# A change to a kernel

A Trainium2 kernel in raw Bass. Each change is traced through the code before it is run; then its result is given, and at the end why.

## The inputs

From the reference program:

~~~python
kernel_name = 'mk_vit_tower_cls_d1_tok_img1024_r4_28602a'
~~~

The reference program's inputs, by name, type and shape:

~~~text
x: float32 [8, 512, 256, 4]
cls_tok: float32 [1, 1, 256]
L0_tok_weight: float32 [256, 4]
L0_tok_weighted_sum: float32 [256, 256]
L0_attn_WQ: float32 [256, 256]
L0_attn_WK: float32 [256, 256]
L0_attn_WV: float32 [256, 256]
L0_attn_WO: float32 [256, 256]
L0_ffn_router_w: float32 [256, 8]
L0_ffn_router_b: float32 [8]
L0_ffn_w1: float32 [8, 256, 64]
L0_ffn_w2: float32 [8, 64, 1024]
L0_ffn_lin2_w: float32 [1024, 256]
L0_ffn_lin2_b: float32 [256]
~~~

## The kernel

This version passes the check below. Parts that the changes do not touch are left out, as marked.

~~~python
from contextlib import ExitStack
import concourse.bass as bass
from concourse import mybir
ALU = mybir.AluOpType
ACT = mybir.ActivationFunctionType
AX_X = mybir.AxisListType.X
F32 = mybir.dt.float32
BF16 = mybir.dt.bfloat16
P = 128
B, S, IN, DD = 8, 512, 256, 4
D, NH, DK = 256, 16, 16
NE, RK, F = 8, 64, 1024
NT = S // P
KX = IN * DD // P
HT = D // P
NC = NE * RK // P
NF = F // P
# ... lines 18 to 22 left out
STACK = DK * len(Q_PART)
MAX_UNITS = [(qt, h, n) for qt, n in ((0, 4), (1, 2), (2, 1), (3, 1)) for h in range(0, NH, n)]
EXP_UNITS = [[(j, 1) for j in range(4)], [(j, 1) for j in range(4)], [(0, 2), (2, 2)], [(0, 4)]]
N_EXP = 4 * sum(len(u) for u in EXP_UNITS)
S_CLS, S_MAX, S_MT, S_EXP = 0, 1, 1 + len(MAX_UNITS), 2 + len(MAX_UNITS)
S_USES = S_EXP + N_EXP
MAX_FROM = 1
SLOTS = 3
# ... lines 31 to 62 stand in the diff
BODY_USES = len(BODY_ORDER)
assert BODY_USES % SLOTS == 0 and S_USES % SLOTS == 0
OFFSET = {"pro": {u: n for n, u in enumerate(PRO_ORDER)},
          "body": {u: n + len(PRO_ORDER) for n, u in enumerate(BODY_ORDER)},
          "last": {u: n + len(PRO_ORDER) for n, u in enumerate(LAST_ORDER)},
# ... lines 68 to 72 left out
def first(b):
    return isinstance(b, int) and b == 0
# ... lines 75 to 83 left out
class Steps:
    def __init__(self, eng, sem):
        self.eng, self.sem, self.base, self.n = eng, sem, 0, 0
    def __call__(self, ins):
        self.n += 1
        ins.then_inc(self.sem, 1)
# ... lines 90 to 96 left out
def build(nc, x, cls_tok, weight, wsum, WQ, WK, WV, WO, rw, rb, w1, w2, lw, lb, out):
    ctx = ExitStack()
    with ctx:
        def sb(name, shape, dt=F32):
            return ctx.enter_context(nc.sbuf_tensor(name, shape, dt))
        def sem(name):
            return ctx.enter_context(nc.semaphore(name))
        bank = [ctx.enter_context(nc.psum_tensor(f"bank{i}", [P, 512], F32)) for i in range(8)]
        scratch = nc.dram_tensor("qk_parts", (3, 4 * P, S), BF16, kind="Internal").ap()
        ident = sb("ident", [P, P])
# ... lines 107 to 116 left out
        wtok = sb("wtok", [P, KX, D])
        wq = sb("wq", [P, HT, 2 * D])
        wv = sb("wv", [P, HT, D])
        wo = sb("wo", [P, HT, D])
        rw_sb = sb("rw_sb", [P, HT, NE])
        rb_sb = sb("rb_sb", [P, NE])
        w1_sb = sb("w1_sb", [P, HT, NE * RK])
# ... lines 124 to 130 left out
        xT = sb("xT", [P, 4, 4 * P])
        hn = sb("hn", [P, NT, D])
        hc = sb("hc", [P, NT, D])
        x1 = sb("x1", [P, NT, D])
        x1b = sb("x1b", [P, NT, D])
        z = sb("z", [P, NT, D])
        zT = sb("zT", [P, HT, S])
        aT = sb("aT", [P, HT, S])
        stats = sb("stats", [P, NT, 6])
# ... lines 140 to 143 left out
        parts = sb("parts", [P, 3, 4, S], BF16)
        qs = sb("qs", [P, NH, S], BF16)
        ks = sb("ks", [P, NH, S], BF16)
        va = sb("va", [P, NT, NH, 2 * DK])
# ... lines 148 to 151 left out
        mT = sb("mT", [P, S], BF16)
        pcls = sb("pcls", [P, NT, NH])
        ocls = sb("ocls", [P, NT, NH, DK + 1])
        pt = sb("pt", [P, 2, 4, S])
        ot = sb("ot", [P, 2, S])
# ... lines 157 to 162 stand in the diff
        cmp1 = sb("cmp1", [P, NT, NE, NE])
        cmp2 = sb("cmp2", [P, NT, NE, NE])
        rank = sb("rank", [P, NT, NE])
        mw = sb("mw", [P, NT, NE])
        tm = sb("tm", [P, 2, NE * RK])
        tT = sb("tT", [P, NC, S])
        g = sb("g", [P, 3, S])
# ... lines 170 to 173 left out
        rest = tm
# ... lines 175 to 187 left out
        z_ready = sem("z_ready")
        first_ready, second_ready, third_ready = sem("first_ready"), sem("second_ready"), sem("third_ready")
# ... lines 190 to 207 left out
        def written(eng, part, name, b):
            ps, full, free, k = d_at(part, name, b)
            eng.wait_ge(full, k + 1)
            return ps, free
        def taken(eng, part, name, b):
            ps, full, free, k = d_at(part, name, b)
            eng.wait_ge(free, k + 1)
# ... lines 215 to 218 left out
        def score_taken(eng, n, b):
            ps, full, free, k = s_at(n, b)
            eng.wait_ge(free, k + 1)
        block = ctx.enter_context(nc.Block())
        @block.sync
        def _(sp):
# ... lines 225 to 230 left out
            def stack(b):
                wait(sp, scr_r, 2 * len(Q_PART) * 16 * b)
                for p, ready in enumerate((first_ready, second_ready, third_ready)):
                    sp.wait_ge(ready, 4 * b + 4)
                    sp.dma_start(scratch[p].rearrange("(a r) t -> r a t", r=P), parts[:, p, :, :]).then_inc(scr_w, 16)
# ... lines 236 to 249 left out
            sp.dma_start(hc[:, 0, :], cls_tok[0].broadcast_to([P, D])).then_inc(cls_in, 16)
            load_x(0, 0)
            load_x(0, 1)
            sp.dma_start(wq[:, :, 0:D], WQ.rearrange("(k p) n -> p k n", p=P)).then_inc(attn_w, 16)
            sp.dma_start(wq[:, :, D:2 * D], WK.rearrange("(k p) n -> p k n", p=P)).then_inc(attn_w, 16)
            sp.dma_start(wv[:, :, :], WV.rearrange("(k p) n -> p k n", p=P)).then_inc(attn_w, 16)
            sp.dma_start(wo[:, :, :], WO.rearrange("(k p) n -> p k n", p=P)).then_inc(attn_w, 16)
            sp.dma_start(rw_sb[:, :, :], rw.rearrange("(k p) n -> p k n", p=P)).then_inc(ffn_in, 16)
            sp.dma_start(rb_sb[:, :], rb.rearrange("(a n) -> a n", a=1).broadcast_to([P, NE])).then_inc(ffn_in, 16)
            for k in range(HT):
                sp.dma_start(w1_sb[:, k, :].rearrange("p (e r) -> p e r", r=RK),
                             w1[:, k * P:(k + 1) * P, :].rearrange("e p r -> p e r")).then_inc(ffn_in, 16)
            sp.dma_start(bias[:, :], lb.rearrange("(a n) -> a n", a=1).broadcast_to([P, D])).then_inc(last_bias, 16)
# ... lines 263 to 287 left out
        def _(pool):
# ... lines 289 to 327 left out
            def third_parts(b, tiles):
                for j in tiles:
                    pool.wait_ge(second_ready, 4 * b + j + 1)
                    if j == 0:
                        wait(pool, scr_w, 48 * b)
                    G.tensor_tensor(parts[:, 2, j, :], rest[:, j % 2, :], parts[:, 1, j, :], ALU.subtract).then_inc(third_ready, 1)
            def cls_values(b):
                pool.wait_ge(pcls_ready, b + 1)
                if first(b):
                    pool.wait_ge(vcls_ready, 2)
                wait(pool, num_ready, 4 * b)
                G.tensor_tensor(ocls[:, :, :, :],
                                pcls[:, :, :].rearrange("p t (h a) -> p t h a", a=1).broadcast_to([P, NT, NH, DK + 1]),
# ... lines 341 to 347 stand in the diff
                G.tensor_tensor(x1b[:, 0:tiles, :], x1[:, 0:tiles, :],
                                bias[:, :].rearrange("p (a d) -> p a d", a=1).broadcast_to([P, tiles, D]),
                                ALU.add).then_inc(x1b_ready, 1)
            rsqrt(0, 1)
            rsqrt(1, NT)
# ... lines 353 to 370 left out
        def _(act):
            A = nc.scalar
            def copy(part, name, b, dst, src):
                ps, free = written(act, part, name, b)
                A.activation(dst, src(ps), ACT.Copy).then_inc(free, 1)
            def first_part(part, b, nb, i):
                if i == 0:
                    wait(act, scr_w, 48 * nb)
                ps, free = written(act, part, ("qk", i), b)
# ... lines 380 to 413 stand in the diff
                        wait(act, lin_full, b)
                    else:
                        act.wait_ge(g_used, (NF - 1) * b + f - 2)
                    ps, free = written(act, part, ("w2", f), b)
                    A.activation(g[:, f % 3, 0:n], ps[:, 0:n], ACT.Gelu).then_inc(free, 1)
            def exps(b, c):
# ... lines 420 to 423 left out
                    wait(act, pv_used, (CHUNKS - 4) * b + (NT - 1) * q + kt + 1)
                n = S - P * (c % NT)
                for u, j, w in units_of(c):
                    ps, free = scored(act, u, b)
                    A.activation(pt[:, c % 2, j:j + w, 0:n], ps[:, 0:w * n].rearrange("p (h n) -> p h n", h=w),
# ... lines 429 to 435 stand in the diff
                gelus(part, b, n)
                act.wait_ge(cs_ready, b + 1)
                wait(act, ocls_ready, b)
                A.activation(pcls[:, :, :], cs[:, :, :], ACT.Exp, scale=DK ** -0.5).then_inc(pcls_ready, 1)
# ... lines 440 to 457 left out
        def _(dve):
            V = nc.vector
            step = Steps(dve, dve_step)
            def layer_norm(n, src, tiles, meanwhile=None):
                even, odd = stats[:, 0:tiles, 0:3], stats[:, 0:tiles, 3:6]
                mean, dif, var = mv[:, 0, 0:tiles], mv[:, 1, 0:tiles], mv[:, 2, 0:tiles]
                V.tensor_tensor(mean, even[:, :, 1], odd[:, :, 1], ALU.add)
                V.tensor_tensor(dif, even[:, :, 1], odd[:, :, 1], ALU.subtract)
                step(V.tensor_tensor(var, even[:, :, 2], odd[:, :, 2], ALU.add))
                V.tensor_scalar(mean, mean, 0.5, None, ALU.mult)
                V.tensor_scalar(var, var, 1.0 / D, EPS, ALU.mult, ALU.add)
                step(V.scalar_tensor_tensor(out=dif, in0=dif, scalar=0.25, in1=dif, op0=ALU.mult, op1=ALU.mult))
                V.tensor_tensor(veps[:, 0:tiles], var, dif, ALU.add).then_inc(var_ready, 1)
                if meanwhile:
                    meanwhile()
                dve.wait_ge(rstd_ready, n + 1)
                for t in range(tiles):
                    ins = V.tensor_scalar(z[:, t, :], src[:, t, :], mv[:, 0, t:t + 1], rstd[:, t:t + 1], ALU.subtract, ALU.mult)
                ins.then_inc(z_ready, 1)
            def copy(part, name, b, dst, src):
                ps, free = written(dve, part, name, b)
                V.tensor_copy(dst, src(ps)).then_inc(free, 1)
            def take_x(part, b, t, half):
                copy(part, ("xt", t, half), b, xT[:, 2 * (t % 2) + half, :], lambda ps: ps[:, :])
            def take_h(part, b, t):
                if part != "pro" and t == 0:
                    dve.wait_ge(hc_ready, b + 1)
                copy(part, ("tok", t), b, hn[:, t, :], lambda ps: ps[:, 0:D])
                taken(dve, part, ("tok", t), b)
                step(V.bn_stats(stats[:, t, :], hn[:, t, :]))
            def split(part, b, nb, j):
                dve.wait_ge(first_ready, 4 * nb + j + 1)
# ... lines 490 to 497 stand in the diff
            def normalise(part, b, q):
                if q == 0:
                    dve.wait_ge(ocls_ready, b + 1)
                ps, free = written(dve, part, ("bt", q), b)
                group = ps[:, :].rearrange("p (t h d) -> p t h d", t=NT, h=4)
                wait(dve, at_ready, 4 * b + q)
                V.tensor_tensor(num[:, :, :, :], group[:, :, :, 0:DK + 1], ocls[:, :, 4 * q:4 * q + 4, :], ALU.add).then_inc(free, 1)
                taken(dve, part, ("bt", q), b)
                V.reciprocal(rden[:, :, :], num[:, :, :, DK]).then_inc(num_ready, 1)
                dve.wait_ge(num_ready, 4 * b + q + 1)
                o = at[:, :, 4 * DK * q:4 * DK * (q + 1)].rearrange("p t (h d) -> p t h d", h=4)
                r = rden[:, :, :].rearrange("p t (h a) -> p t h a", a=1).broadcast_to([P, NT, 4, DK])
# ... lines 510 to 516 stand in the diff
                bias_lg = rb_sb[:, :].rearrange("p (a e) -> p a e", a=1).broadcast_to([P, tiles, NE])
                if first(j):
                    dve.wait_ge(ffn_in, 64)
                step(V.tensor_tensor(own_lg, logits, bias_lg, ALU.add))
                step(V.tensor_reduce(lmax[:, 0:tiles], own_lg, AX_X, ALU.max))
                V.tensor_tensor(own_lg, own_lg, over_experts(lmax), ALU.subtract).then_inc(free, 1)
# ... lines 523 to 533 left out
                step(V.tensor_tensor(eq, eq, low, ALU.mult))
                step(V.tensor_tensor(gt, gt, eq, ALU.add))
                step(V.tensor_reduce(rank[:, 0:tiles, :], gt, AX_X, ALU.add))
                step(V.scalar_tensor_tensor(out=mw[:, 0:tiles, :], in0=rank[:, 0:tiles, :], scalar=2.0,
# ... lines 538 to 563 stand in the diff
                if new:
                    dve.wait_ge(third_ready, 4 * j + 4)
                router(part, b, j, tiles)
                for t in range(tiles):
                    if t >= 2:
                        written(dve, part, ("tt", t - 2), b)
                    ps, free = written(dve, part, ("w1", t), b)
                    V.tensor_tensor(tm[:, t % 2, :].rearrange("p (e r) -> p e r", r=RK), ps[:, :].rearrange("p (e r) -> p e r", r=RK),
                                    mw[:, t, :].rearrange("p (e a) -> p e a", a=1).broadcast_to([P, NE, RK]), ALU.mult).then_inc(free, 1)
            def finish(b, tiles):
                dve.wait_ge(lin_full, b + 1)
                dve.wait_ge(x1b_ready, b + 1)
                for t in range(tiles):
                    V.tensor_tensor(x1b[:, t, :], bank[3 + t // 2][:, D * (t % 2):D * (t % 2 + 1)], x1b[:, t, :], ALU.add).then_inc(out_ready, 1)
            def maxima(b):
                ps, free = scored(dve, S_CLS, b)
                wait(dve, pcls_ready, b)
                V.tensor_copy(cs[:, :, :], ps[:, 0:NT * NH].rearrange("p (t h) -> p t h", h=NH)).then_inc(free, 1)
                for i, (qt, h, w) in enumerate(MAX_UNITS):
                    n = P * (qt + 1)
                    ps, free = scored(dve, S_MAX + i, b)
                    V.tensor_reduce(top[:, qt, h:h + w], ps[:, 0:w * n].rearrange("p (h n) -> p h n", h=w), AX_X, ALU.max).then_inc(free, 1)
# ... lines 586 to 594 left out
            def max_rows(b):
                ps, free = scored(dve, S_MT, b)
                V.tensor_copy(mT[STACK:P, :], ps[STACK:P, :]).then_inc(free, 1)
                score_taken(dve, S_MT, b)
                for q in range(4):
                    V.tensor_copy(qs[STACK:P, 4 * q:4 * q + 4, :],
                                  mT[STACK:P, :].rearrange("p (a t) -> p a t", a=1).broadcast_to([P - STACK, 4, S])).then_inc(qs_max, 1)
            def turn(part, b, tiles, new=True):
                maxima(b)
                max_rows(b)
# ... lines 605 to 629 stand in the diff
            V.tensor_copy(ks[STACK:P, :, :], select[STACK:P, :].rearrange("p (h a) -> p h a", a=1).broadcast_to([P - STACK, NH, S])).then_inc(stack_set, 1)
            taken(dve, "pro", ("wrep",), 0)
            for k in range(KX):
                ps, free = written(dve, "pro", ("wtok", k), 0)
                V.tensor_tensor(wtok[:, k, :], ps[:, 0:D], wrep, ALU.mult).then_inc(free, 1)
            taken(dve, "pro", ("ck",), 0)
            for ht in range(HT):
                ins = V.tensor_scalar(kblk[:, ht, :], headmask[:, ht, :], kc[:, ht:ht + 1], None, ALU.mult)
            ins.then_inc(kblk_ready, 1)
            taken(dve, "pro", ("cv",), 0)
            V.tensor_copy(at[:, 0, :].rearrange("p (h d) -> p h d", d=DK), vcls[:, :, 0:DK]).then_inc(vcls_ready, 1)
            for t in range(NT):
                take_x("pro", 0, t, 0)
# ... lines 643 to 648 stand in the diff
            per = step.n - before
            with dve.Fori(1, B - 1) as b:
                step.loop(b - 1, per)
                turn("body", b, NT)
# ... lines 653 to 656 left out
        def _(pe):
            T = nc.tensor
            def d_bank(part, name, b):
                ps, full, free, k = d_at(part, name, b)
                wait(pe, free, k)
                return ps, full
            def s_bank(n, b):
                ps, full, free, k = s_at(n, b)
                wait(pe, free, k)
                return ps, full
            def transpose_tiles(part, name, b, src, tiles):
                for ht in range(HT):
                    ps, full = d_bank(part, (name, ht), b)
                    for t in range(tiles):
                        ins = T.transpose(ps[:, t * P:(t + 1) * P], src[:, t, ht * P:(ht + 1) * P], ident[:, :])
                    ins.then_inc(full, 1)
            def xt(part, b, t, half):
                nb = 0 if part == "pro" else b + 1
                if half == 0:
                    pe.wait_ge(x_full[t % 2], 32 * nb + 16 * (t // 2) + 16)
                ps, full = d_bank(part, ("xt", t, half), b)
# ... lines 678 to 699 stand in the diff
                pe.wait_ge(ot_ready, 4 * b + q + 1)
                ps, full = d_bank(part, ("bt", q), b)
                for t in range(NT):
                    ins = T.transpose(ps[:, t * P:(t + 1) * P], ot[:, q % 2, t * P:(t + 1) * P], ident[:, :])
                ins.then_inc(full, 1)
# ... lines 705 to 712 stand in the diff
                for c in range(NC):
# ... lines 714 to 770 stand in the diff
                        taken(pe, tail_of(b)[0], ("tt", t), tail_of(b)[1])
                    if first(b):
                        pe.wait_ge(ffn_w, 32)
                ps, full = d_bank(part, ("w2", f), b)
                for c in range(NC):
                    ins = T.matmul(ps[:, 0:n], w2_sb[:, c, f * P:(f + 1) * P], tT[:, c, 0:n], start=(c == 0), stop=(c == NC - 1),
                                   skip_group_check=True)
                    if c < NC - 1:
                        between()
                ins.then_inc(full, 1)
                between()
            def ffn_out(part, b, f, n, between=lambda: None):
                taken(pe, part, ("w2", f), b)
                if f == 0:
                    wait(pe, ot_ready, 4 * b)
                for t in range(n // P):
                    ins = T.matmul(bank[3 + t // 2][:, D * (t % 2):D * (t % 2 + 1)], g[:, f % 3, t * P:(t + 1) * P], lw_sb[:, f, :],
                                   start=(f == 0 and t % 2 == 0), stop=(f == NF - 1), skip_group_check=True)
                    if t < n // P - 1:
                        between()
                ins.then_inc(g_used if f < NF - 1 else lin_full, 1)
                between()
            def cls_scores(b):
                ps, full = s_bank(S_CLS, b)
                part, turn_ = brought_up(b)
# ... lines 796 to 806 stand in the diff
                ps, full = s_bank(S_MAX + i, b)
                if i == 0:
                    pe.wait_ge(scr_r, 2 * len(Q_PART) * 16 * (b + 1))
                for j in range(w):
                    T.matmul(ps[:, j * n:(j + 1) * n], qs[0:STACK, h0 + j, qt * P:(qt + 1) * P], ks[0:STACK, h0 + j, 0:n],
                             start=True, stop=False, skip_group_check=True)
                    ins = T.matmul(ps[:, (j + 1) * n - P:(j + 1) * n], identb[:, :], maskq[:, :],
                                   start=False, stop=True, skip_group_check=True)
                ins.then_inc(full, 1)
            def turn_maxima(b):
                pe.wait_ge(mhl_ready, b + 1)
                ps, full = s_bank(S_MT, b)
                for t in range(NT):
                    ins = T.matmul(ps[STACK:P, t * P:(t + 1) * P], mhl[:, t, :], identb[:, :], start=True, stop=True)
                ins.then_inc(full, 1)
            def exp_unit(b, c, u, j, w):
                kt, n = c % NT, S - P * (c % NT)
                ps, full = s_bank(u, b)
                for i in range(w):
# ... lines 826 to 828 left out
                    ins = T.matmul(ps[:, i * n:i * n + P], identb[:, :], maskk[:, :], start=False, stop=True, skip_group_check=True)
                ins.then_inc(full, 1)
            def values(b, c):
                q, kt = c // NT, c % NT
                n = S - P * kt
                for u, _, _ in units_of(c):
                    score_taken(pe, u, b)
                if kt == 0:
                    if q < 2:
                        pe.wait_ge(out_ready, 4 * b + 1)
                    else:
                        pe.wait_ge(ot_ready, 4 * b + q - 1)
                for j in range(4):
# ... lines 842 to 898 stand in the diff
                tail(part, b, new, NT)
            pe.wait_ge(consts, CONSTS)
            pe.wait_ge(identb_ready, 1)
            pe.wait_ge(tok_w, 32)
            for i in range(HT):
                ps, full = d_bank("pro", ("ws", i), 0)
                for a in range(HT):
                    ins = T.transpose(ps[:, a * P:(a + 1) * P], ws_sb[:, a, i * P:(i + 1) * P], ident[:, :])
                ins.then_inc(full, 1)
            ps, full = d_bank("pro", ("wt",), 0)
            for a in range(HT):
                ins = T.transpose(ps[0:DD, a * P:(a + 1) * P], w_sb[:, a, :], ident[:, :])
            ins.then_inc(full, 1)
            taken(pe, "pro", ("wt",), 0)
            ps, full = d_bank("pro", ("wrep",), 0)
            T.matmul(ps[:, 0:D], spread4[:, :], wT[:, :], start=True, stop=True).then_inc(full, 1)
            both("pro", "ws", 0)
            for k in range(KX):
                ps, full = d_bank("pro", ("wtok", k), 0)
                T.matmul(ps[:, 0:D], spread[:, k % 4, :], wsT[:, k // 4, :], start=True, stop=True).then_inc(full, 1)
            pe.wait_ge(z_ready, 1)
            transpose_tiles("pro", "czt", 0, z, 1)
# ... lines 921 to 923 left out
            for ht in range(HT):
                for k in range(HT):
                    ins = T.matmul(ps[:, ht * P:(ht + 1) * P], wq[:, k, D + ht * P:D + (ht + 1) * P], zT[:, k, 0:P],
                                   start=(k == 0), stop=(k == HT - 1))
            ins.then_inc(full, 1)
            project("pro", ("cv",), 0, lambda k: zT[:, k, 0:P], lambda k: wv[:, k, :], D)
            for i in range(KX):
                taken(pe, "pro", ("wtok", i), 0)
# ... lines 932 to 939 stand in the diff
            with pe.Fori(1, B - 1) as b:
                turn("body", b, S)
            turn("last", B - 1, S, False)
            for f in range(NF):
                ffn_mid("end", B, f, S)
                if f:
                    ffn_out("end", B, f - 1, S)
# ... lines 947 to 949 left out
def kernel(**inputs):
# ... lines 951 to 955 left out
    for name in INPUTS:
# ... lines 957 to 960 left out
        args.append(nc.dram_tensor("in_" + name, a.shape, mybir.dt.from_np(a.dtype), kind="ExternalInput").ap())
    args.append(nc.dram_tensor("out_h", (B, S + 1, D), F32, kind="ExternalOutput").ap())
# ... lines 963 to 965 left out
~~~

## The check

Each version is built for the chip and then run in the instruction-level simulator with its race detector on. The run must end, and the outputs must be finite and agree with the reference within bounds. A version can fail by a data race, a semaphore race, a deadlock, NaN or inf, wrong values, a read of memory that it has not written, or a refusal by the build. The simulator fills memory that was never written with NaN and refuses most reads of bytes that still belong to an earlier tile.

## Change 1, to the kernel above

~~~diff
--- before.py
+++ after.py
@@ -31,32 +31,32 @@
 CONSTS = 20
 def tok_uses(t):
     return [("xt", t, 0), ("xt", t, 1), ("tok", t)]
+UP_USES = [("zt1", 0), ("zt1", 1), ("qk", 0)]
 def tail_uses(new, tiles):
     def filler(*uses):
         return list(uses) if new else []
-    out = filler(("zt1", 0), ("zt1", 1), ("qk", 0))
-    out += [("bt", 3)] if tiles == NT else []
-    out += filler(("qk", 1)) + [("att", 0), ("att", 1)] + filler(("qk", 2))
-    out += [("wo", t) for t in range(tiles)]
-    out += filler(("qk", 3), ("v", 0), ("v", 1)) + [("zt2", 0), ("zt2", 1)] + filler(("v", 2)) + [("rt",)]
+    out = filler(("qk", 1)) + ([("bt", 3)] if tiles == NT else [])
+    out += filler(("qk", 2)) + [("att", 0), ("att", 1)] + filler(("qk", 3))
+    out += [("wo", t) for t in range(0, tiles, 2)]
+    out += filler(("v", 0)) + [("zt2", 0), ("zt2", 1)] + filler(("v", 2)) + [("lt",)]
     if tiles < NT:
-        return out + [("w1", 0), ("tt", 0)] + filler(("v", 3))
-    return out + [("w1", 0), ("w1", 1), ("w1", 2), ("tt", 0), ("w1", 3), ("tt", 1), ("tt", 2)] + filler(("v", 3)) + [("tt", 3)]
+        return out + [("w1", 0), ("rt",), ("tt", 0)]
+    return out + [("w1", 0), ("rt",), ("w1", 1), ("w1", 2), ("tt", 0), ("w1", 3), ("tt", 1), ("tt", 2), ("tt", 3)]
 def attention_uses(new):
-    out = [("xt", 0, 0), ("xt", 0, 1)] if new else []
+    out = tok_uses(0) + tok_uses(1)[0:2] if new else []
     for q in range(4):
-        if new:
-            out.append(("tok", q))
+        if new and q + 1 < NT:
+            out.append(("tok", q + 1))
         if q:
             out.append(("bt", q - 1))
-        if new and q + 1 < NT:
-            out += [("xt", q + 1, 0), ("xt", q + 1, 1)]
-    return out
+        if new and q + 2 < NT:
+            out += tok_uses(q + 2)[0:2]
+    return out + (UP_USES if new else [])
 W2_USES = [("w2", f) for f in range(NF)]
 PRO_ORDER = (
     [("ws", 0), ("ws", 1), ("wt",), ("wrep",)] + [("wtok", k) for k in range(KX)]
     + [("czt", 0), ("czt", 1), ("ck",), ("cv",)]
-    + [u for t in range(NT) for u in tok_uses(t)] + tail_uses(True, 1)
+    + [u for t in range(NT) for u in tok_uses(t)] + UP_USES + tail_uses(True, 1)
 )
 BODY_ORDER = W2_USES + attention_uses(True) + tail_uses(True, NT)
 LAST_ORDER = W2_USES + attention_uses(False) + tail_uses(False, NT)
@@ -157,6 +157,7 @@
         num = sb("num", [P, NT, 4, DK + 1])
         rden = sb("rden", [P, NT, 4])
         at = sb("at", [P, NT, D])
+        lgT = sb("lgT", [P, S])
         lg = sb("lg", [P, NT, NE])
         lmax = sb("lmax", [P, NT])
         lsum = sb("lsum", [P, NT])
@@ -341,7 +342,7 @@
                                 vcls[:, :, :].rearrange("p (a h) d -> p a h d", a=1).broadcast_to([P, NT, NH, DK + 1]),
                                 ALU.mult).then_inc(ocls_ready, 1)
             def add_bias(part, b, j, tiles):
-                taken(pool, part, ("wo", tiles - 1), b)
+                taken(pool, part, ("wo", 2 * ((tiles - 1) // 2)), b)
                 wait(pool, out_stored, 16 * j)
                 if first(j):
                     pool.wait_ge(last_bias, 16)
@@ -380,34 +381,36 @@
                 if i < HT:
                     A.activation(qT[:, i, :], ps[:, :], ACT.Copy)
                 A.activation(parts[:, 0, i, :], ps[:, :], ACT.Copy).then_inc(first_ready, 1)
-            def v_tile(part, b, t):
-                copy(part, ("v", t), b, va[:, t, :, 0:DK], lambda ps: ps[:, 0:D].rearrange("p (h d) -> p h d", d=DK))
+            def second_part(part, b, i):
+                taken(act, part, ("qk", i), b)
+                A.activation(parts[:, 1, i, :], rest[:, i % 2, :], ACT.Copy).then_inc(second_ready, 1)
+            def v_tiles(part, b, t):
+                copy(part, ("v", t), b, va[:, t:t + 2, :, 0:DK], lambda ps: ps[:, :].rearrange("p (t h d) -> p t h d", t=2, d=DK))
             def tT_tile(part, b, t):
                 copy(part, ("tt", t), b, tT[:, :, t * P:(t + 1) * P], lambda ps: ps[:, :].rearrange("p (c n) -> p c n", c=NC))
             def tail(part, b, nb, new, tiles):
                 if new:
-                    copy(part, ("zt1", 0), b, zT[:, 0, :], lambda ps: ps[:, :])
                     first_part(part, b, nb, 0)
                     first_part(part, b, nb, 1)
+                    second_part(part, b, 0)
+                    first_part(part, b, nb, 2)
+                    second_part(part, b, 1)
                 copy(part, ("att", 0), b, aT[:, 0, 0:tiles * P], lambda ps: ps[:, 0:tiles * P])
                 if new:
-                    first_part(part, b, nb, 2)
+                    second_part(part, b, 2)
                     first_part(part, b, nb, 3)
                     if part == "pro":
                         act.wait_ge(va_set, 1)
-                    v_tile(part, b, 0)
-                    v_tile(part, b, 1)
+                    v_tiles(part, b, 0)
                 copy(part, ("zt2", 0), b, aT[:, 0, 0:tiles * P], lambda ps: ps[:, 0:tiles * P])
                 if new:
-                    v_tile(part, b, 2)
+                    second_part(part, b, 3)
+                    v_tiles(part, b, 2)
+                copy(part, ("lt",), b, lgT[0:NE, 0:tiles * P], lambda ps: ps[0:NE, 0:tiles * P])
                 taken(act, part, ("rt",), b)
                 A.activation(lg[:, 0:tiles, :], lg[:, 0:tiles, :], ACT.Exp).then_inc(lexp, 1)
-                for t in range(min(tiles, NT - 1)):
+                for t in range(tiles):
                     tT_tile(part, b, t)
-                if new:
-                    v_tile(part, b, 3)
-                if tiles == NT:
-                    tT_tile(part, b, NT - 1)
             def gelus(part, b, n):
                 for f in range(NF):
                     if f < 3:
@@ -429,7 +432,7 @@
                                  ACT.Exp, scale=DK ** -0.5).then_inc(free, 1)
             def copy_h(b):
                 part, turn_ = tail_of(b)
-                taken(act, part, ("wo", 0 if first(b) else NT - 1), turn_)
+                taken(act, part, ("wo", 0 if first(b) else NT - 2), turn_)
                 A.activation(hc[:, :, :], hn[:, :, :], ACT.Copy).then_inc(hc_ready, 1)
             def turn(part, b, n, new=True):
                 copy_h(b)
@@ -490,8 +493,9 @@
                 wait(dve, third_ready, 4 * nb + j - 1)
                 ps, free = written(dve, part, ("qk", j), b)
                 V.tensor_tensor(rest[:, j % 2, :], ps[:, :], parts[:, 0, j, :], ALU.subtract).then_inc(free, 1)
-                taken(dve, part, ("qk", j), b)
-                V.tensor_copy(parts[:, 1, j, :], rest[:, j % 2, :]).then_inc(second_ready, 1)
+            def take_z(part, b):
+                copy(part, ("zt1", 0), b, zT[:, 0, :], lambda ps: ps[:, :])
+                copy(part, ("zt1", 1), b, zT[:, 1, :], lambda ps: ps[:, :])
             def take_group(b, q):
                 dve.wait_ge(pv_full, 4 * b + q + 1)
                 V.tensor_copy(ot[:, q % 2, :], bank[3 + q % 2][:, :]).then_inc(ot_ready, 1)
@@ -510,7 +514,7 @@
                 V.tensor_tensor(o, num[:, :, :, 0:DK], r, ALU.mult).then_inc(at_ready, 1)
             def router(part, b, j, tiles):
                 ps, free = written(dve, part, ("rt",), b)
-                logits = ps[:, 0:tiles * NE].rearrange("p (t e) -> p t e", e=NE)
+                logits = ps[:, 0:tiles * P].rearrange("p (t e) -> p t e", e=P)[:, :, 0:NE]
                 own_lg = lg[:, 0:tiles, :]
                 def over_experts(a):
                     return a[:, 0:tiles].rearrange("p (t a) -> p t a", a=1).broadcast_to([P, tiles, NE])
@@ -538,26 +542,28 @@
                                             in1=own_lg, op0=ALU.is_lt, op1=ALU.mult))
             def tail(part, b, j, new, tiles):
                 if new:
-                    copy(part, ("zt1", 1), b, zT[:, 1, :], lambda ps: ps[:, :])
+                    split(part, b, j, 0)
                 if tiles == NT:
                     take_group(b, 3)
                 if new:
-                    split(part, b, j, 0)
+                    split(part, b, j, 1)
                 if tiles == NT:
                     normalise(part, b, 3)
-                if new:
-                    split(part, b, j, 1)
                 copy(part, ("att", 1), b, aT[:, 1, 0:tiles * P], lambda ps: ps[:, 0:tiles * P])
                 if new:
                     split(part, b, j, 2)
-                for t in range(tiles):
+                for t in range(0, tiles, 2):
+                    w = min(2, tiles)
                     if part != "pro" and t == 0:
                         dve.wait_ge(hc_ready, b + 1)
                         dve.wait_ge(x1b_ready, b + 1)
                     ps, free = written(dve, part, ("wo", t), b)
-                    V.tensor_tensor(x1[:, t, :], ps[:, 0:D], hc[:, t, :], ALU.add).then_inc(free, 1)
+                    V.tensor_tensor(x1[:, t:t + w, :], ps[:, 0:w * D].rearrange("p (t d) -> p t d", t=w), hc[:, t:t + w, :],
+                                    ALU.add).then_inc(free, 1)
                     taken(dve, part, ("wo", t), b)
-                    step(V.bn_stats(stats[:, t, :], x1[:, t, :]))
+                    for i in range(t, t + w):
+                        ins = V.bn_stats(stats[:, i, :], x1[:, i, :])
+                    step(ins)
                 n = {"pro": 2, "last": 2 * B + 1}[part] if part != "body" else 2 * b + 4
                 layer_norm(n, x1, tiles, (lambda: split(part, b, j, 3)) if new else None)
                 copy(part, ("zt2", 1), b, aT[:, 1, 0:tiles * P], lambda ps: ps[:, 0:tiles * P])
@@ -605,25 +611,31 @@
                 if new:
                     take_x(part, b, 0, 0)
                     take_x(part, b, 0, 1)
+                    take_h(part, b, 0)
+                    take_x(part, b, 1, 0)
+                    take_x(part, b, 1, 1)
                 finish(b, tiles)
                 for q in range(4):
                     if q:
                         take_group(b, q - 1)
-                    if new:
-                        take_h(part, b, q)
+                    if new and q + 1 < NT:
+                        take_h(part, b, q + 1)
+                    if new and q + 2 == NT:
+                        layer_norm(2 * b + 3, hn, NT)
                     if q:
                         normalise(part, b, q - 1)
-                    if new and q + 1 < NT:
-                        take_x(part, b, q + 1, 0)
-                        take_x(part, b, q + 1, 1)
-                if new:
-                    layer_norm(2 * b + 3, hn, NT)
+                    if new and q + 2 < NT:
+                        take_x(part, b, q + 2, 0)
+                        take_x(part, b, q + 2, 1)
+                if new:
+                    take_z(part, b)
                 tail(part, b, b + 1, new, NT)
             dve.wait_ge(consts, CONSTS)
             V.tensor_copy(identb[:, :], ident[:, :]).then_inc(identb_ready, 1)
             dve.wait_ge(cls_in, 16)
             step(V.bn_stats(stats[:, 0, :], hc[:, 0, :]))
             layer_norm(0, hc, 1)
+            V.memset(lgT[:, :], 0.0)
             V.memset(va[:, :, :, DK:DK + 1], 1.0)
             V.memset(va[:, :, :, DK + 1:2 * DK], 0.0).then_inc(va_set, 1)
             V.memset(vcls[:, :, DK:DK + 1], 1.0).then_inc(vcls_ready, 1)
@@ -643,6 +655,7 @@
                 take_x("pro", 0, t, 1)
                 take_h("pro", 0, t)
             layer_norm(1, hn, NT)
+            take_z("pro", 0)
             tail("pro", 0, 0, True, 1)
             before = step.n
             turn("body", 0, 1)
@@ -678,22 +691,36 @@
                 for k in range(4):
                     ins = T.transpose(ps[:, k * P:(k + 1) * P], xin[:, t % 2, (4 * half + k) * P:(4 * half + k + 1) * P], ident[:, :])
                 ins.then_inc(full, 1)
-            def tok(part, b, t, half):
-                taken(pe, part, ("xt", t, half), b)
-                if half == 0:
+            def tok(part, b, t, quarter):
+                if quarter % 2 == 0:
+                    taken(pe, part, ("xt", t, quarter // 2), b)
+                if quarter == 0:
                     ps, full = d_bank(part, ("tok", t), b)
                 else:
                     ps, full, _, _ = d_at(part, ("tok", t), b)
-                for k in range(4):
-                    ins = T.matmul(ps[:, 0:D], xT[:, 2 * (t % 2) + half, k * P:(k + 1) * P], wtok[:, 4 * half + k, :],
-                                   start=(half == 0 and k == 0), stop=(half == 1 and k == 3), skip_group_check=True)
-                if half == 1:
+                for k in (2 * quarter, 2 * quarter + 1):
+                    ins = T.matmul(ps[:, 0:D], xT[:, 2 * (t % 2) + k // 4, (k % 4) * P:(k % 4 + 1) * P], wtok[:, k, :],
+                                   start=(k == 0), stop=(k == KX - 1), skip_group_check=True)
+                if quarter == 3:
                     ins.then_inc(full, 1)
             def project(part, name, b, lhs, rhs, width):
                 ps, full = d_bank(part, name, b)
                 for k in range(HT):
                     ins = T.matmul(ps[:, 0:width], lhs(k), rhs(k), start=(k == 0), stop=(k == HT - 1))
                 ins.then_inc(full, 1)
+            def bring_up(part, b):
+                def zt1(ht):
+                    ps, full = d_bank(part, ("zt1", ht), b)
+                    for t in range(NT):
+                        ins = T.transpose(ps[:, t * P:(t + 1) * P], z[:, t, ht * P:(ht + 1) * P], ident[:, :])
+                    ins.then_inc(full, 1)
+                def qk0():
+                    both(part, "zt1", b)
+                    qk_tile(part, b, 0)
+                def after_norm():
+                    pe.wait_ge(z_ready, 2 if part == "pro" else 2 * b + 4)
+                    zt1(0)
+                return [after_norm, lambda: zt1(1), qk0]
             def qk_tile(part, b, j):
                 project(part, ("qk", j), b, lambda k: wq[:, k, j * P:(j + 1) * P], lambda k: zT[:, k, :], S)
             def back(part, b, q):
@@ -705,8 +732,15 @@
             def both(part, name, b):
                 taken(pe, part, (name, 0), b)
                 taken(pe, part, (name, 1), b)
-            def v_tile(part, b, t):
-                project(part, ("v", t), b, lambda k: zT[:, k, t * P:(t + 1) * P], lambda k: wv[:, k, :], D)
+            def pair(part, name, b, t0, tiles, src, w):
+                ps, full = d_bank(part, (name, t0), b)
+                for t in range(t0, min(t0 + 2, tiles)):
+                    for k in range(HT):
+                        ins = T.matmul(ps[:, D * (t - t0):D * (t - t0 + 1)], src[:, k, t * P:(t + 1) * P], w[:, k, :],
+                                       start=(k == 0), stop=(k == HT - 1))
+                ins.then_inc(full, 1)
+            def w1_tile(part, b, t):
+                project(part, ("w1", t), b, lambda k: aT[:, k, t * P:(t + 1) * P], lambda k: w1_sb[:, k, :], NE * RK)
             def weighted(part, b, t):
                 taken(pe, part, ("w1", t), b)
                 ps, full = d_bank(part, ("tt", t), b)
@@ -714,57 +748,51 @@
                     ins = T.transpose(ps[:, c * P:(c + 1) * P], tm[:, t % 2, c * P:(c + 1) * P], ident[:, :])
                 ins.then_inc(full, 1)
             def tail(part, b, new, tiles):
-                if new:
-                    pe.wait_ge(z_ready, 2 if part == "pro" else 2 * b + 4)
-                    transpose_tiles(part, "zt1", b, z, NT)
                 if tiles == NT:
                     values(b, CHUNKS - 1)
                 if new:
-                    both(part, "zt1", b)
-                    qk_tile(part, b, 0)
+                    qk_tile(part, b, 1)
                 if tiles == NT:
                     back(part, b, 3)
                 if new:
-                    qk_tile(part, b, 1)
+                    qk_tile(part, b, 2)
                 if tiles == NT:
                     pe.wait_ge(at_ready, 4 * b + 4)
                 else:
                     pe.wait_ge(vcls_ready, 2)
                 transpose_tiles(part, "att", b, at, tiles)
                 if new:
-                    qk_tile(part, b, 2)
+                    qk_tile(part, b, 3)
                 both(part, "att", b)
-                for t in range(tiles):
-                    project(part, ("wo", t), b, lambda k: aT[:, k, t * P:(t + 1) * P], lambda k: wo[:, k, :], D)
-                if new:
-                    qk_tile(part, b, 3)
-                    v_tile(part, b, 0)
-                    v_tile(part, b, 1)
+                for t in range(0, tiles, 2):
+                    pair(part, "wo", b, t, tiles, aT, wo)
+                if new:
+                    pair(part, "v", b, 0, NT, zT, wv)
                 pe.wait_ge(z_ready, 2 * b + 5 if part == "body" else {"pro": 3, "last": 2 * B + 2}[part])
                 transpose_tiles(part, "zt2", b, z, tiles)
                 if new:
-                    v_tile(part, b, 2)
+                    pair(part, "v", b, 2, NT, zT, wv)
                 both(part, "zt2", b)
                 if part == "pro":
                     pe.wait_ge(ffn_in, 64)
+                ps, full = d_bank(part, ("lt",), b)
+                for k in range(HT):
+                    ins = T.matmul(ps[0:NE, 0:tiles * P], rw_sb[:, k, :], aT[:, k, 0:tiles * P], start=(k == 0), stop=(k == HT - 1))
+                ins.then_inc(full, 1)
+                w1_tile(part, b, 0)
+                taken(pe, part, ("lt",), b)
                 ps, full = d_bank(part, ("rt",), b)
                 for t in range(tiles):
-                    o = ps[:, t * NE:(t + 1) * NE]
-                    for k in range(HT):
-                        ins = T.matmul(o, aT[:, k, t * P:(t + 1) * P], rw_sb[:, k, :], start=(k == 0), stop=(k == HT - 1))
-                ins.then_inc(full, 1)
-                for t in range(min(tiles, NT - 1)):
-                    project(part, ("w1", t), b, lambda k: aT[:, k, t * P:(t + 1) * P], lambda k: w1_sb[:, k, :], NE * RK)
+                    ins = T.transpose(ps[:, t * P:(t + 1) * P], lgT[:, t * P:(t + 1) * P], ident[:, :])
+                ins.then_inc(full, 1)
+                if tiles == NT:
+                    w1_tile(part, b, 1)
+                    w1_tile(part, b, 2)
                 weighted(part, b, 0)
                 if tiles == NT:
-                    t = NT - 1
-                    project(part, ("w1", t), b, lambda k: aT[:, k, t * P:(t + 1) * P], lambda k: w1_sb[:, k, :], NE * RK)
-                    weighted(part, b, 1)
-                    weighted(part, b, 2)
-                if new:
-                    v_tile(part, b, 3)
-                if tiles == NT:
-                    weighted(part, b, 3)
+                    w1_tile(part, b, 3)
+                    for t in range(1, NT):
+                        weighted(part, b, t)
             def ffn_mid(part, b, f, n, between=lambda: None):
                 if f == 0:
                     for t in range(n // P):
@@ -796,11 +824,13 @@
                 taken(pe, part, ("qk", 1), turn_)
                 if first(b):
                     pe.wait_ge(kblk_ready, 1)
-                for qt in range(NT):
+                def tile(qt):
                     for ht in range(HT):
                         ins = T.matmul(ps[:, qt * NH:(qt + 1) * NH], qT[:, ht, qt * P:(qt + 1) * P], kblk[:, ht, :],
-                                       start=(ht == 0), stop=(ht == HT - 1))
-                ins.then_inc(full, 1)
+                                       start=(ht == 0), stop=(ht == HT - 1), skip_group_check=True)
+                    if qt == NT - 1:
+                        ins.then_inc(full, 1)
+                return iter([lambda qt=qt: tile(qt) for qt in range(NT)])
             def max_unit(b, i):
                 qt, h0, w = MAX_UNITS[i]
                 n = P * (qt + 1)
@@ -842,57 +872,52 @@
                     ins = T.matmul(bank[3 + q % 2][32 * j:32 * j + 32, P * kt:S], va[:, kt, 4 * q + j, :], pt[:, c % 2, j, 0:n],
                                    start=(kt == 0), stop=(kt == NT - 1), skip_group_check=True)
                 ins.then_inc(pv_full if kt == NT - 1 else pv_used, 1)
+            def nothing():
+                pass
             def attend_group(part, b, q, new):
                 c = NT * q
                 pe.wait_ge(qs_max, 4 * b + q + 1)
                 units = [[lambda c=c, u=u: exp_unit(b, c, *u) for u in units_of(c)] for c in range(c, c + NT)]
-                units[0][0]()
-                units[0][1]()
-                if q:
-                    values(b, c - 1)
-                if new:
-                    tok(part, b, q, 0)
-                units[0][2]()
-                if new:
-                    tok(part, b, q, 1)
-                units[0][3]()
-                units[1][0]()
-                values(b, c)
-                units[1][1]()
-                if q:
-                    back(part, b, q - 1)
-                units[1][2]()
-                if new and q + 1 < NT:
-                    xt(part, b, q + 1, 0)
-                units[1][3]()
-                units[2][0]()
-                values(b, c + 1)
-                if new and q + 1 < NT:
-                    xt(part, b, q + 1, 1)
-                units[2][1]()
-                units[3][0]()
-                values(b, c + 2)
+                tok_step = [lambda i=i: tok(part, b, q + 1, i) for i in range(4)] if new and q + 1 < NT else [nothing] * 4
+                back_step = (lambda: back(part, b, q - 1)) if q else nothing
+                before = (lambda: values(b, c - 1)) if q else nothing
+                x_step = [lambda i=i: xt(part, b, q + 2, i) for i in range(2)] if new and q + 2 < NT else [nothing] * 2
+                up = bring_up(part, b) if new and q + 1 == NT else [nothing] * 3
+                for item in (
+                        units[0][0], tok_step[0], units[0][1], before, units[0][2], tok_step[1], units[0][3], tok_step[2],
+                        units[1][0], lambda: values(b, c), units[1][1], tok_step[3], units[1][2], back_step, up[0],
+                        units[1][3], x_step[0], up[1], units[2][0], lambda: values(b, c + 1), units[2][1], x_step[1], up[2],
+                        units[3][0], lambda: values(b, c + 2)):
+                    item()
             def turn(part, b, n, new=True):
                 units = iter(range(len(MAX_UNITS)))
+                cls_tiles = cls_scores(b)
                 def one_unit():
                     for i in units:
                         max_unit(b, i)
                         break
+                def one_cls_tile():
+                    for tile in cls_tiles:
+                        tile()
+                        break
                 for f in range(NF - 1):
-                    between = one_unit if f >= MAX_FROM else lambda: None
-                    if f == MAX_FROM:
-                        cls_scores(b)
+                    between = one_unit if f >= MAX_FROM else one_cls_tile
                     ffn_mid(part, b, f, n, between)
                     if f:
                         ffn_out(part, b, f - 1, n, between)
                 for i in units:
                     max_unit(b, i)
                 ffn_mid(part, b, NF - 1, n)
-                ffn_out(part, b, NF - 2, n)
-                turn_maxima(b)
                 if new:
                     xt(part, b, 0, 0)
                     xt(part, b, 0, 1)
+                turn_maxima(b)
+                ffn_out(part, b, NF - 2, n)
+                if new:
+                    for i in range(4):
+                        tok(part, b, 0, i)
+                    xt(part, b, 1, 0)
+                    xt(part, b, 1, 1)
                 ffn_out(part, b, NF - 1, n)
                 for q in range(4):
                     attend_group(part, b, q, new)
@@ -932,8 +957,10 @@
             for t in range(NT):
                 for half in range(2):
                     xt("pro", 0, t, half)
-                for half in range(2):
-                    tok("pro", 0, t, half)
+                for i in range(4):
+                    tok("pro", 0, t, i)
+            for stage in bring_up("pro", 0):
+                stage()
             tail("pro", 0, True, 1)
             pe.wait_ge(stack_set, 1)
             turn("body", 0, P)
~~~

### Trace

1. The hunks in order.
- Use lists: `UP_USES`, reordered `tail_uses` and `attention_uses`, paired `wo` and `v`, new `lt`.
- `lgT` [128,512] fp32.
- `add_bias` and `copy_h`: indices of the paired `wo`.
- ACT: `second_part` takes over `parts[:,1]` and `second_ready`; `v_tiles`; the `lt` copy; `zt1` half 0 goes to DVE.
- DVE: `split` loses its copy; `take_z`; strided router logits; paired `x1`; `take_h`, `take_x` and the norm move earlier; memset of `lgT`.
- PE: quartered `tok`, `bring_up`, `pair`, transposed logits, cls scores tile by tile, new order in `attend_group` and `turn`.

2. Does `BODY_USES % SLOTS == 0` still hold? W2 gives 8. Attention gives 5 + (1+2) + (1+1+2) + (1+1) + 1 + 3 = 18. The tail gives qk1, bt3, qk2, att×2, qk3, wo×2, v0, zt2×2, v2, lt (13) and w1/rt/tt (9), so 22. The total 48 is divisible by 3.

3. Does PE claim D banks in list order? In `turn`: w2 0..7, xt00, xt01, tok0 at quarter 0, xt10, xt11. Group 0: tok1, xt20, xt21. Group 1: tok2, bt0, xt30, xt31. Group 2: tok3, bt1. Group 3: bt2, zt1 0, zt1 1, qk0. The tail follows `tail_uses`, including `w1 0, rt, w1 1, w1 2, tt 0, w1 3, tt 1..3`. The prologue with one tile ends `lt, w1 0, rt, tt 0`, and the last turn drops the fillers on both sides. The orders agree.

4. Can the start of a turn lock? xt00, xt01 and tok0 reuse the banks of w2 5, 6, 7. Gelu 7 waits for `g_used` 7b+5, that is ffn_out 0..4, all issued earlier. `turn_maxima` is issued before tok0 waits for `take_x`; DVE reaches `take_x` after `max_rows`, which needs only that matmul. xt10 and xt11 reuse the banks of xt00 and xt01, which DVE has copied. `finish` waits on `lin_full`, whose ffn_out(7) follows xt11 on PE, and DVE takes tok0, xt10 and xt11 before `finish`. No cycle among these engines. SP's later `load_x` calls are left out; tile 1 is now needed before ffn_out(7), and the printed lines cannot show SP's order against the output store.

5. xT slots: `take_x(2)` rewrites slots 0,1 after `take_h(0)`; `take_x(3)` rewrites 2,3 after `take_h(1)`; the next turn's tile 1 comes after `take_h(3)`. Those `written` waits follow the PE reads. Closed.

6. Groups. DVE at q=1: take_group(0), take_h(2), normalise(0), take_x(3). PE at q=1: tok2 with values(3) between its quarters, bt0, xt3. Consistent. At q=2 the norm runs after take_h(3), so all four `stats` rows exist; its count 2b+3 makes `z_ready` reach 2b+4, which is what `after_norm` awaits. At q=3 PE's `both(zt1)` waits for `take_z`, behind take_group(2) and normalise(2); values(11) and bt2 are issued before. Closed.

7. The q/k parts in the tail. After bt2=a, zt1=b,c, qk0=a: qk1=b, bt3=c, qk2=a needs split 0, att0=b needs split 1, att1=c, qk3=a needs split 2. DVE runs split 0, group 3, split 1, normalise 3, att1, split 2; ACT runs first 0, first 1, second 0, first 2, second 1, att0, second 2, first 3. Each wait points to earlier work. v0 takes qk3's bank, freed by split 3 inside the norm's `meanwhile`, after first 3. Closed.

8. Memory order of `second_part`. `taken(act, ..., ("qk", i))` follows the `rest` write, as `split` increments `free`. Split j+2 waits `third_ready` 4nb+j+1; third part j waits `second_ready` 4nb+j+1, so both readers of that `rest` slot are done. Overwriting `parts[:,1]` is guarded because first part 0, earlier on ACT, waits `scr_w` 48·nb. The `tm` writes wait `third_ready` 4j+4.

9. Could Pool lock on second part 3? ACT now issues it after the zt2 copy, hence after `z_ready` and `rstd_ready`. If Pool ran `third_parts` for tile 3 before the x1 `rsqrt`, a cycle would close. Pool's call order is left out. The helper takes `tiles`, so a split around `rsqrt` is expressible, but the printed lines do not decide it. Third parts 0..2 do not need that norm.

10. Paired `wo` and `v`: 2·256 fp32 fill one bank. The second tile's `start=True` clears bits after the first tile's sum is complete. The Trainium skill's PSUM page says `first_mm` clears bits, not data, so the first half survives. DVE reads both halves in one op; `taken` precedes the two `bn_stats`, and `step` sits on the second. Consumers wait for `wo 2` (or 0 for one tile), the last pair. Closed.

11. Logits. `lt`: stationary [128,8], moving up to 512 columns, output on 8 partitions: legal. ACT writes `lgT[0:NE]`; the transpose reads all 128 rows. Are rows 8..127 written? `V.memset(lgT[:, :], 0.0)` precedes the `va_set` increment on the same queue, ACT waits `va_set` in the prologue before its `lt` copy, and PE waits `taken lt`. Would NaN mix in otherwise? Either way, zeros are there. The router takes columns 0..7 of each 128-wide block, matching the transpose. The next `lgT` write comes after `rt` was taken.

12. Banks at the end: lt reuses zt2 0, w1 0 zt2 1, rt v2 (copied by ACT before lt), w1 1 lt, w1 2 w1 0, tt0 rt, w1 3 w1 1, tt1 w1 2, tt2 tt0, tt3 w1 3. DVE's waits for tt0 and tt1 at t=2 and 3 meet transposes issued already or whose inputs are ready. The last turn shifts this but stays forward-only.

13. Cls scores: `one_cls_tile` runs only at f=0. ffn_mid with NC=4 calls `between` three times plus once, so four tiles are emitted and `full` is incremented before the first max unit. Each tile finishes its two-matmul sum at once. The bank differs from w2's.

14. Space: `lgT` adds 2,048 bytes per partition. Large buffers bring use within reach of 208 KiB, but many sizes are left out and no total can be formed.

15. Weighing: every printed path is ordered, and no certain fault was found. The riskiest new access is the full read of `lgT`, closed by the memset before `va_set`. Remaining doubts are unseen Pool order (step 9), SP order (step 4) and space. A pass is forecast, with deadlock the next likeliest.

Verdict before the run: it passes the check (chance of passing: 77 in 100).

### Result

The version passed the check.

## Why change 1 passed

A near version deadlocked:

~~~text
DeadlockException: Deadlock detected!
simulate(): machine quiescent with 25 timeline(s) still parked — deadlock:
  core 0 I-1106: parked on SemWait { wait: SyncWait { sync_type: semaphore, id: 107, ant_name: Some("d_full1"), wait_mode: sem_ge_imm, wait_value: Some(7), wait_reg: None }, receive_overhead_ns: 7 }
  core 0 I-2249: parked on SemWait { wait: SyncWait { sync_type: semaphore, id: 130, ant_name: Some("z_ready"), wait_mode: sem_ge_imm, wait_value: Some(2), wait_reg: None }, receive_overhead_ns: 12 }
[cut]
~~~

From that version to this one:

~~~diff
--- before.py
+++ after.py
@@ -158,5 +158,5 @@
         rden = sb("rden", [P, NT, 4])
         at = sb("at", [P, NT, D])
-        lgT = sb("lgT", [NE, S])
+        lgT = sb("lgT", [P, S])
         lg = sb("lg", [P, NT, NE])
         lmax = sb("lmax", [P, NT])
@@ -407,5 +407,5 @@
                     second_part(part, b, 3)
                     v_tiles(part, b, 2)
-                copy(part, ("lt",), b, lgT[:, 0:tiles * P], lambda ps: ps[0:NE, 0:tiles * P])
+                copy(part, ("lt",), b, lgT[0:NE, 0:tiles * P], lambda ps: ps[0:NE, 0:tiles * P])
                 taken(act, part, ("rt",), b)
                 A.activation(lg[:, 0:tiles, :], lg[:, 0:tiles, :], ACT.Exp).then_inc(lexp, 1)
@@ -515,5 +515,5 @@
             def router(part, b, j, tiles):
                 ps, free = written(dve, part, ("rt",), b)
-                logits = ps[:, 0:tiles * NE].rearrange("p (t e) -> p t e", e=NE)
+                logits = ps[:, 0:tiles * P].rearrange("p (t e) -> p t e", e=P)[:, :, 0:NE]
                 own_lg = lg[:, 0:tiles, :]
                 def over_experts(a):
@@ -636,4 +636,5 @@
             step(V.bn_stats(stats[:, 0, :], hc[:, 0, :]))
             layer_norm(0, hc, 1)
+            V.memset(lgT[:, :], 0.0)
             V.memset(va[:, :, :, DK:DK + 1], 1.0)
             V.memset(va[:, :, :, DK + 1:2 * DK], 0.0).then_inc(va_set, 1)
@@ -783,5 +784,5 @@
                 ps, full = d_bank(part, ("rt",), b)
                 for t in range(tiles):
-                    ins = T.transpose(ps[:, t * NE:(t + 1) * NE], lgT[:, t * P:(t + 1) * P], ident[0:NE, 0:NE])
+                    ins = T.transpose(ps[:, t * P:(t + 1) * P], lgT[:, t * P:(t + 1) * P], ident[:, :])
                 ins.then_inc(full, 1)
                 if tiles == NT:
@@ -959,6 +960,6 @@
                 for i in range(4):
                     tok("pro", 0, t, i)
-                for stage in bring_up("pro", 0):
-                    stage()
+            for stage in bring_up("pro", 0):
+                stage()
             tail("pro", 0, True, 1)
             pe.wait_ge(stack_set, 1)
~~~

The change could most easily break where the prologue calls `bring_up`. Its first stage runs `pe.wait_ge(z_ready, 2 if part == "pro" else 2 * b + 4)`. The first `z_ready` increment comes from `layer_norm(0, hc, 1)`. The second comes from `layer_norm(1, hn, NT)`, which DVE reaches only after `take_x` and `take_h` for all four tiles. PE must therefore issue every `xt` and `tok` before that wait. The passing code does so: `for stage in bring_up("pro", 0):` stands outside the loop over `t`.

The near version had that call inside the loop, so PE waited after tile 0. The message shows `z_ready` parked at 2 and `d_full1` parked at 7. In `PRO_ORDER`, 16 uses precede the tokens, then `xt 0 0`, `xt 0 1`, `tok 0` are uses 16 to 18 and `xt 1 0` is use 19. With three slots in rotation, 19 is slot 1, seventh fill. The `d_full1` wait is thus likely DVE's for `("xt", 1, 0)`, which PE had not issued; `d_at` is not printed. The rule comes from the code: both engine streams are in order and each waits for something later in the other. The body avoids it by making `bring_up` only in the group with `q + 1 == NT`, after `take_h(3)` and the norm at q = 2.

The trace in hindsight. No single step decided it. Step 3 checked the list order and step 6 checked `z_ready` for the body (2b+4), but the place of `bring_up` against the prologue's `t` loop was never traced, although the near version broke exactly there. Step 15's "every printed path is ordered" therefore went further than the steps. The 48 uses, the bank reuse of steps 7 and 12 and the four cls tiles recount correctly. Steps 4, 9 and 14 left doubts on unprinted SP order, Pool order and space; the pass settles them for the build and simulator, while a chip run is not run.

To carry over. When a wait moves into a helper that is called stage by stage, check at every call site, the prologue included, that the waiting engine has already issued all the work on which the awaited increment depends.
